# A change to a kernel

A Trainium2 kernel in raw Bass. Each change is traced through the code before it is run; then its result is given, and at the end why.

## The inputs

From the reference program:

~~~python
kernel_name = 'mk_prb_d1_jaxref_r8_b2efb3'
~~~

The reference program's inputs, by name, type and shape:

~~~text
L0_attn_x: float32 [8, 1024, 128]
L0_attn_ln_w: float32 [128]
L0_attn_ln_b: float32 [128]
L0_attn_W_in: float32 [772, 128]
L0_attn_conv_w: float32 [512, 4]
L0_attn_conv_b: float32 [512]
L0_attn_dt_bias: float32 [4]
L0_attn_A_log: float32 [4]
L0_attn_D: float32 [4]
L0_attn_rms_w: float32 [256]
L0_attn_W_out: float32 [128, 256]
L0_ffn_kernel_router_DE: float32 [128, 8]
L0_ffn_kernel_gating_EDF: float32 [8, 128, 256]
L0_ffn_kernel_up_EDF: float32 [8, 128, 256]
L0_ffn_kernel_down_EFD: float32 [8, 256, 128]
~~~

## The kernel

This version passes the check below. Parts that the changes do not touch are left out, as marked.

~~~python
from contextlib import ExitStack
import concourse.bass as bass
from concourse import mybir
F32 = mybir.dt.float32
F32R = mybir.dt.float32r
BF16 = mybir.dt.bfloat16
I32 = mybir.dt.int32
ALU = mybir.AluOpType
ACT = mybir.ActivationFunctionType
AX = mybir.AxisListType.X
P = 128
NB, SEQ, D = 8, 1024, 128
NT = NB * SEQ // P
NH, HD = 4, 64
DI = NH * HD
NS = 128
CONV = DI + 2 * NS
TAPS = 4
PADW = 4
SW = SEQ + PADW
GT = 512
GC = GT // P
NG = NB * SEQ // GT
SC = SEQ // P
NCT = CONV // P
NAT = NCT + DI // P
XT0, BT, CT, ZT0 = 0, 2, 3, 4
ORDER = (BT, CT, XT0, XT0 + 1, ZT0, ZT0 + 1)
HALO = TAPS - 1
E, F = 8, 256
K = 2
ROUTE = E + NH
PS = 2 * P
MP = K * NT * P // PS + E
ROW = D + 4
R = 4
EPS = 1e-5
EXP_FLOOR = -104.0
MASKED = -1.0e30
def program(nc, x, ln_w, ln_b, w_in_t, w_dt, conv_w, conv_b, dt_bias, a_log, d_skip, rms_w, w_out_t,
            router, gate_w, up_w, down_w, out):
    ctx = ExitStack()
    with ctx:
        def sb(name, shape, dt=F32):
            return ctx.enter_context(nc.sbuf_tensor(name, shape, dt))
        def sem(name):
            return ctx.enter_context(nc.semaphore(name))
        bank = [ctx.enter_context(nc.psum_tensor(f"bank{i}", [P, 512], F32)) for i in range(8)]
        slots_d = nc.dram_tensor("slots_d", (MP * PS, ROW), F32, kind="Internal").ap()
        moe_d = nc.dram_tensor("moe_d", (K * NT * P, D), F32, kind="Internal").ap()
        cs_d = nc.dram_tensor("cs_d", (2, NT * NH * P), F32, kind="Internal").ap()
        ncs_d = nc.dram_tensor("ncs_d", (2 * NH, NT, P), F32, kind="Internal").ap()
# ... lines 53 to 62 left out
        ident = sb("ident", [P, P])
# ... lines 64 to 93 left out
        b_sb = sb("b_sb", [P, 2, NS])
# ... lines 95 to 141 left out
        a_xn, a_tp, a_xt, a_xw, a_hi, a_lo, a_rt, a_rs = (sem(n) for n in (
            "a_xn", "a_tp", "a_xt", "a_xw", "a_hi", "a_lo", "a_rt", "a_rs"))
        a_exp, dabs, dexp, adt_done, cs_ps, cs_copied, e_done, dsub_done, csT_ps, csp_done = (sem(n) for n in (
            "a_exp", "dabs", "dexp", "adt_done", "cs_ps", "cs_copied", "e_done", "dsub_done", "csT_ps", "csp_done"))
        gap_done, gap_exp, oh_done, rank_ps, top2_done, top2_exp, dp_done, dp_exp, slots_done, eid_done = (
            sem(n) for n in ("gap_done", "gap_exp", "oh_done", "rank_ps", "top2_done", "top2_exp", "dp_done",
                             "dp_exp", "slots_done", "eid_done"))
        proj_ps, proj_done, halo_done, tap0_done, taps_done, silu_done, gate_silu = (sem(n) for n in (
            "proj_ps", "proj_done", "halo_done", "tap0_done", "taps_done", "silu_done", "gate_silu"))
        (dd_done, l_done, front_done, b_done, m_done, xdt_done, xde_done, mid_done, yo_done, y_done, keep_done,
         state_done, yt_done, skip_done, gate_done, sq_done, o_done, o_kept, row_done, xn_done) = (sem(n) for n in (
            "dd_done", "l_done", "front_done", "b_done", "m_done", "xdt_done", "xde_done", "mid_done", "yo_done",
            "y_done", "keep_done", "state_done", "yt_done", "skip_done", "gate_done", "sq_done", "o_done", "o_kept",
            "row_done", "xn_done"))
        (xt_done, xts_done, gu_done, silu_m, h_done, ht_done, hts_done, id_done, out_done, ym_done) = (
            sem(n) for n in ("xt_done", "xts_done", "gu_done", "silu_m", "h_done", "ht_done", "hts_done", "id_done",
                             "out_done", "ym_done"))
        ms_done, rms_sq, rms_done, resid_done, moe_sum, part_done, total_done = (sem(n) for n in (
            "ms_done", "rms_sq", "rms_done", "resid_done", "moe_sum", "part_done", "total_done"))
        def heads_b(t, n):
            return t[:, n, :].unsqueeze(2).broadcast_to([P, NH, HD])
        def by_head(t):
            return t.rearrange("p (h c) -> p h c", h=NH)
        def tile_ix(nn):
            return bass.ds(nn, 1)
        def heads_b2(t, nn):
            return t[:, tile_ix(nn), :].rearrange("p a h -> p (a h)").unsqueeze(2).broadcast_to([P, NH, HD])
        def store_sum(sp, k):
            sp.wait_ge(total_done, k + 1)
            o = (k % 2) * 3072
            sp.dma_start(out[:, 8 * k:8 * k + 8, :].rearrange("p t d -> p (t d)"), act[:, o:o + 1024])\
                .then_inc(st_sum[k % 2], 16)
        block = ctx.enter_context(nc.Block())
        def over_sequences(eng, body):
            body(0)
            with eng.Fori(1, NB - 1) as b:
                body(b)
            body(NB - 1)
        def over_pairs(eng, stages):
            lags = [lag for _, lag in stages]
            lo = 1 + -(-max(lags) // R)
            hi = (MP + min(lags)) // R
            def turn(m, checked):
                for r in range(R):
                    for fn, lag in stages:
                        if not checked or 0 <= m * R + r - lag < MP:
                            fn(m + (r - lag) // R, (r - lag) % R)
            for m in range(lo):
                turn(m, True)
            with eng.Fori(lo, hi) as m:
                turn(m, False)
            for m in range(hi, -(-(MP + max(lags)) // R)):
                turn(m, True)
        def is_first(m):
            return isinstance(m, int) and m <= 0
        def is_last(b):
            return isinstance(b, int) and b == NB - 1
        def group_act(g):
            return act[:, (g % 2) * NAT * GT:(g % 2 + 1) * NAT * GT].rearrange("p (t n) -> p t n", n=GT)
        def in_group(j):
            return slice((j % GC) * P, (j % GC + 1) * P)
        @block.sync
        def _(sp):
# ... lines 205 to 227 left out
            def dd_loads(b):
                for i in range(SC // 2):
                    if not (is_first(b) and i < 2):
                        sp.wait_ge(dd_done, b * SC + 2 * i - 2)
                    n = b * SC + 2 * i
                    sp.dma_start(dd_l[0:8, i % 2, :, :].bitcast(F32), ncs_d[:, bass.ds(n, 2), :])\
                        .then_inc(ld_dd[i % 2], 16)
                    sp.dma_start(dd_r[8:10, i % 2, :].bitcast(F32), cs_d[:, bass.ds(n * NH * P, 2 * NH * P)])\
                        .then_inc(ld_dd[i % 2], 16)
            over_sequences(sp, dd_loads)
            sp.wait_ge(gate_done, NT)
            sp.wait_ge(mid_done, NT)
            sp.dma_start(gu_sb.rearrange("p (e g f) -> p e g f", e=E, g=2)[:, :, 0, :],
                         gate_w.rearrange("e d f -> d e f")).then_inc(ld_moe_w, 16)
# ... lines 242 to 247 left out
            def slot_load(m, r):
                if not is_first(m):
                    sp.wait_ge(id_done, (m - 1) * R + r + 1)
                sp.dma_start(rows[:, r, :, :], slots_d[bass.ds((m * R + r) * PS, PS), :]
                             .rearrange("(p c) v -> p c v", c=2)).then_inc(ld_slot[r], 16)
# ... lines 253 to 272 left out
        def _(pool):
            n = [0]
            def chain(ins):
                n[0] += 1
                ins.then_inc(pool_chain, 1)
                pool.wait_ge(pool_chain, n[0])
# ... lines 279 to 301 left out
            chain(pool.iota(tokid, pattern=[[P, NT]], base=0, channel_multiplier=1))
            pool.tensor_copy(ident_b[:, :], ident[:, :]).then_inc(consts, 1)
            pool.wait_ge(norm_done, 2)
            pool.wait_ge(st_zero, 16 * 8)
            pool.wait_ge(slots_done, 1)
            def inputs_to_end(nn, u):
                pool.wait_ge(xdt_done, nn + 1)
                nc.gpsimd.tensor_tensor(by_head(xde[:, u, :]), by_head(xdt[:, u, :]), heads_b2(e_end, nn),
                                        ALU.mult).then_inc(xde_done, 1)
            def scatter(b, j):
                nn, r = b * SC + j, j % R
# ... lines 313 to 324 left out
                for c in range(K):
                    nc.gpsimd.indirect_dma_start(
                        out=slots_d, out_offset=bass.IndirectOffsetOnAxis(ap=slot_st[:, r, c:c + 1], axis=0),
                        in_=rows[:, r, c, :], in_offset=None).then_inc(scat[r], 16)
            def sequence(b):
                for j in range(SC):
                    nn = b * SC + j
                    if j:
                        pool.wait_ge(state_done, nn)
                        nc.gpsimd.tensor_tensor(by_head(state_k[:, :]), by_head(state[:, :]),
                                                heads_b2(e_tot, nn), ALU.mult).then_inc(keep_done, 1)
                    if not (is_last(b) and j == SC - 1):
                        inputs_to_end(nn + 1, (j + 1) % 2)
                    scatter(b, j)
            inputs_to_end(0, 0)
            over_sequences(pool, sequence)
            def moe_scatter(m, r):
                pool.wait_ge(id_done, m * R + r + 1)
                pool.wait_ge(ym_done, m * R + r + 1)
                pool.sem_inc(scatters, 1)
                for c in range(2):
                    nc.gpsimd.indirect_dma_start(
                        out=moe_d, out_offset=bass.IndirectOffsetOnAxis(ap=slot_st[:, r, c:c + 1], axis=0),
                        in_=ym[r][:, c * D:(c + 1) * D], in_offset=None,
                        bounds_check=K * NT * P - 1, oob_is_err=False).then_inc(st_moe[r], 16)
            over_pairs(pool, [(moe_scatter, 0)])
            for k in range(8):
# ... lines 352 to 356 left out
        def _(act_e):
            A = nc.scalar.activation
            n = [0]
            def chain(ins):
                n[0] += 1
                ins.then_inc(act_chain, 1)
                act_e.wait_ge(act_chain, n[0])
# ... lines 364 to 368 left out
            A(a_pos, alog_in, ACT.Exp).then_inc(a_exp, 1)
            A(w_hi[:, :], w_raw, ACT.Copy).then_inc(w_hi_done, 1)
            for i in range(2):
                A(wo_sb[:, i, :], wo_raw[:, i, :], ACT.Copy, scale=rms_c[:, i:i + 1]).then_inc(w_hi_done, 1)
            def group(it):
                for u in range(2):
                    g = it * 2 + u
                    act_e.wait_ge(a_tp, g + 1)
                    if not is_first(it):
                        act_e.wait_ge(a_rt, g - 1)
                        act_e.wait_ge(a_lo, g - 1)
                    A(xt_g[u], bank[u][:, :], ACT.Copy).then_inc(a_xt, 1)
                    A(xwf[u], bank[u][:, :], ACT.Identity, bias=lnb_c, scale=lnw_c).then_inc(a_xw, 1)
                    act_e.wait_ge(sq_q, 1)
                    act_e.wait_ge(a_xw, g + 1)
                    A(xw_hi[:, bass.ds(it * SW + PADW + u * GT, GT)], xwf[u], ACT.Copy).then_inc(a_hi, 1)
            group(0)
            with act_e.Fori(1, NB) as it:
# ... lines 387 to 403 left out
            act_e.wait_ge(eid_done, 1)
            def keep_proj(g6, i, par):
                act_e.wait_ge(proj_ps, g6 + i + 1)
                t = ORDER[i]
                A(proj[:, t, HALO:] if t < NCT else group_act(par)[:, t, :], bank[0][:, :], ACT.Copy)\
                    .then_inc(proj_done, 1)
            def tap0(g6, i, par):
                act_e.wait_ge(proj_done, g6 + i + 1)
                t = ORDER[i]
                A(group_act(par)[:, t, :], proj[:, t, HALO:], ACT.Identity, bias=cb_c[:, t:t + 1],
                  scale=taps[:, t, HALO:]).then_inc(tap0_done, 1)
            def halo(g, par):
                src = proj[:, :, GT:] if par else xw_hi[:, 0:HALO].bitcast(F32).unsqueeze(1).broadcast_to([P, NCT, HALO])
                A(proj[:, :, 0:HALO], src, ACT.Copy).then_inc(halo_done, 1)
                act_e.wait_ge(halo_done, g + 1)
            def silu(g, par):
                act_e.wait_ge(taps_done, (g + 1) * NCT * HALO)
                act_e.wait_ge(proj_done, (g + 1) * NAT)
                conv, gate = (act[:, (par * NAT + t) * GT:(par * NAT + t + n) * GT]
                              for t, n in ((0, NCT), (NCT, NAT - NCT)))
                A(conv, conv, ACT.Silu).then_inc(silu_done, 1)
                A(gate, gate, ACT.Silu).then_inc(gate_silu, 1)
            def decays(nn, u):
                act_e.wait_ge(dd_done, nn + 1)
                A(l_sb[:, u, :], bank[2][:, :], ACT.Exp).then_inc(l_done, 1)
            halo(0, 0)
            for i in range(NAT):
                keep_proj(0, i, 0)
                if i < NCT:
                    tap0(0, i, 0)
            silu(0, 0)
            decays(0, 0)
            def row(nn, r, uses):
                act_e.wait_ge(norm_done, 2)
                if uses is not None:
                    act_e.wait_ge(scat[r], 16 * K * uses)
                t = tile_ix(nn)
                A(rows[:, r, 0, 0:D], x_sb[:, t, :].rearrange("p a d -> p (a d)"), ACT.Identity,
                  bias=nmr1[:, t], scale=r1[:, t]).then_inc(xn_done, 1)
            def keep_out(nn):
                act_e.wait_ge(norm_done, 2)
                act_e.wait_ge(o_done, nn + 1)
                act_e.wait_ge(xn_done, nn + 1)
                A(x_sb[:, tile_ix(nn), :].rearrange("p a d -> p (a d)"), bank[7][:, 0:D], ACT.Copy)
                A(ssq[:, tile_ix(nn)], bank[7][:, D:D + 1], ACT.Copy).then_inc(o_kept, 1)
            def square(nn, u):
                act_e.wait_ge(gate_done, nn + 1)
                A(sq[:, u, :], yg[:, u, :], ACT.Square).then_inc(sq_done, 1)
            def sequence(b):
                first, last = is_first(b), is_last(b)
                for j in range(SC):
                    nn, q, g = b * SC + j, j % GC, j // GC
                    more = not (last and g == 1)
                    nxt, g6 = b * 2 + g + 1, (b * 2 + g + 1) * NAT
                    if not (last and j == SC - 1):
                        decays(nn + 1, (j + 1) % 2)
                    if more and q == 0:
                        halo(nxt, 1 - g)
                    if more and q < 3:
                        keep_proj(g6, 2 * q, 1 - g)
                    if more and q == 0:
                        tap0(g6, 0, 1 - g)
                    if more and q == 3:
                        silu(nxt, 1 - g)
                    if not (first and j < 4):
                        keep_out(nn - 4)
                    if not (first and j < 2):
                        square(nn - 2, j % 2)
                    if more and q == 1:
                        tap0(g6, 2, 1 - g)
                    row(nn, j % R, None if first and j < R else b * 2 + j // R)
                    if more and q < 3:
                        keep_proj(g6, 2 * q + 1, 1 - g)
                    if more and q < 2:
                        tap0(g6, 2 * q + 1, 1 - g)
            over_sequences(act_e, sequence)
            keep_out(NT - 4)
            keep_out(NT - 3)
            for n_ in (NT - 2, NT - 1):
                square(n_, n_ % 2)
            for n_ in (NT - 2, NT - 1):
                keep_out(n_)
            act_e.wait_ge(ms_done, 1)
            A(t_b, t_a, ACT.Sqrt).then_inc(rms_sq, 1)
            def silu_pair(m, r):
                act_e.wait_ge(gu_done, m * R + r + 1)
                for c in range(2):
                    a = A(l_sb[:, r % 2, c * F:(c + 1) * F], bank[2 + 2 * (r % 2) + c][:, 0:F], ACT.Silu)
                a.then_inc(silu_m, 1)
            def hidden_keep(m, r):
                act_e.wait_ge(ht_done, m * R + r + 1)
                A(ht[r % 2], bank[6 + r % 2][:, :], ACT.Copy).then_inc(hts_done, 1)
            over_pairs(act_e, [(silu_pair, 1), (hidden_keep, 2)])
            act_e.wait_ge(rms_done, 1)
            for k in range(8):
                act_e.wait_ge(ld_sum[k % 2], 48 * (k // 2 + 1))
                for i in range(8):
                    t, o = 8 * k + i, (k % 2) * 3072 + i * D
                    A(act[:, o:o + D], act[:, o:o + D], ACT.Identity, bias=nmr1[:, t:t + 1],
                      scale=r12[:, t:t + 1]).then_inc(resid_done, 1)
        @block.tensor
        def _(pe):
            mm = nc.tensor.matmul
            pe.wait_ge(lnb_done, 1)
            mm(bank[7][:, 0:NH], lnb_b[:, :], wdt_sb[:, :], start=True, stop=True).then_inc(dtb_ps, 1)
            pe.wait_ge(wdt_done, 1)
            pe.wait_ge(consts, 2)
            def group(it):
                for u in range(2):
                    g = it * 2 + u
                    for i in range(4):
                        pe.wait_ge(a_xn, g * 4 + i + 1)
                        if i == 0 and not is_first(it):
                            pe.wait_ge(a_xt, g - 1)
                            pe.wait_ge(a_xw, g - 1)
# ... lines 519 to 535 left out
            csf = cs_sb[:, :, :].rearrange("p t h -> p (t h)")
            nc.tensor.transpose(bank[6][:, 0:P], csf[:, 0:P], ident[:, :])
            nc.tensor.transpose(bank[6][:, P:2 * P], csf[:, P:2 * P], ident[:, :]).then_inc(csT_ps, 1)
            pe.wait_ge(oh_done, 1)
            ohf = oh_b.rearrange("p t e -> p (t e)")
# ... lines 541 to 544 left out
            for done in (a_hi, a_xt, a_xw, a_rs):
                pe.wait_ge(done, NG)
            pe.wait_ge(a_lo, NG)
            def project(b, half, g6, i):
                if not (isinstance(g6, int) and g6 + i < 1):
                    pe.wait_ge(proj_done, g6 + i)
                t = ORDER[i]
                c = slice(DI + t * P, DI + (t + 1) * P) if t < NCT else slice((t - NCT) * P, (t - NCT + 1) * P)
                for a, (w, v) in enumerate(((w_hi, xw_hi), (w_hi, xw_lo), (w_lo, xw_hi))):
                    m = mm(bank[0][:, :], w[:, c], v[:, bass.ds(b * SW + PADW + half * GT, GT)], start=(a == 0),
                           stop=(a == 2))
                m.then_inc(proj_ps, 1)
            def exponents(b, j):
                nn, pr, o = b * SC + j, (j // 2) % 2, j % 2
                pe.wait_ge(ld_dd[pr], 32 * (b * 2 + j // 4 + 1))
                if not (is_first(b) and j < 1):
                    pe.wait_ge(l_done, nn)
                mm(bank[2][:, :], dd_l[:, pr, o, :], dd_r[:, pr, o * NH * P:(o + 1) * NH * P], start=True, stop=False)
                mm(bank[2][:, :], ident_b[:, :], mask_b[:, :].unsqueeze(1).broadcast_to([P, NH, P]),
                   start=False, stop=True).then_inc(dd_done, 1)
            def front(b, j):
                if j % GC == 0:
                    pe.wait_ge(silu_done, b * 2 + j // GC + 1)
                ab, cs, fb = group_act(j // GC), in_group(j), bank[3 + j % 2]
                mm(fb[:, 0:P], ab[:, BT, cs], ab[:, CT, cs], start=True, stop=True)
                for i, t in enumerate((XT0, XT0 + 1, BT)):
                    tp = nc.tensor.transpose(fb[:, (i + 1) * P:(i + 2) * P], ab[:, t, cs], ident[:, :])
                tp.then_inc(front_done, 1)
            def middle(b, j):
                nn, u = b * SC + j, j % 2
                if is_first(b) and j < 1:
                    pe.wait_ge(m_done, 1)
                else:
                    pe.wait_ge(y_done, nn)
                pe.wait_ge(xde_done, nn + 1)
                for h in range(NH):
                    mm(bank[5][:, h * HD:(h + 1) * HD], m_sb[:, u, h * P:(h + 1) * P],
                       xdt[:, u, h * HD:(h + 1) * HD], start=True, stop=True)
                if j:
                    mm(bank[5][:, DI:2 * DI], group_act(j // GC)[:, CT, in_group(j)], state[:, :], start=True, stop=True)
                mm(bank[6][:, 0:DI], b_sb[:, u, :], xde[:, u, :], start=True, stop=True).then_inc(mid_done, 1)
            def turn_y(nn, u, early):
                pe.wait_ge(y_done, nn + 1)
                if not early:
                    pe.wait_ge(skip_done, nn)
                for c in range(2):
                    tp = nc.tensor.transpose(bank[1][:, c * P:(c + 1) * P], y_sb[:, u, c * P:(c + 1) * P], ident[:, :])
                tp.then_inc(yt_done, 1)
            def project_out(nn, u, early):
                pe.wait_ge(sq_done, nn + 1)
                if not early:
                    pe.wait_ge(o_kept, nn)
                for c in range(2):
                    mm(bank[7][:, 0:D], yg[:, u, c * P:(c + 1) * P], wo_sb[:, c, :], start=(c == 0), stop=(c == 1))
                for c in range(2):
                    m = mm(bank[7][:, D:D + 1], sq[:, u, c * P:(c + 1) * P], ones[:, 0:1], start=(c == 0),
                           stop=(c == 1))
                m.then_inc(o_done, 1)
            pe.wait_ge(e_done, 2)
            pe.wait_ge(csp_done, 4)
            for i in range(NAT):
                project(0, 0, 0, i)
            exponents(0, 0)
            front(0, 0)
            def sequence(b):
                first, last = is_first(b), is_last(b)
                for j in range(SC):
                    nn, q, g = b * SC + j, j % GC, j // GC
                    ahead = not (last and j == SC - 1)
                    more = not (last and g == 1) and q < 3
                    nxt = (b if g == 0 else b + 1), 1 - g, (b * 2 + g + 1) * NAT
                    if ahead:
                        exponents(b, j + 1)
                    if ahead and q < 3:
                        front(b, j + 1)
                    if more:
                        project(*nxt, 2 * q)
                    if not (first and j < 3):
                        project_out(nn - 3, (j - 3) % 2, first and j < 4)
                    middle(b, j)
                    if not (first and j < 1):
                        turn_y(nn - 1, (j - 1) % 2, first and j < 2)
                    if more:
                        project(*nxt, 2 * q + 1)
                    if ahead and q == 3:
                        front(b, j + 1)
            over_sequences(pe, sequence)
            project_out(NT - 3, (NT - 3) % 2, False)
            turn_y(NT - 1, (NT - 1) % 2, False)
            project_out(NT - 2, (NT - 2) % 2, False)
            project_out(NT - 1, (NT - 1) % 2, False)
            pe.wait_ge(o_kept, NT)
            pe.wait_ge(ld_moe_w, 48)
            def expert(m, r):
                return pe.value_load(eid[0:1, bass.ds(m * R + r, 1)], min_val=0, max_val=E - 1)
            def gate_up(m, r):
                ex = expert(m, r)
                pe.wait_ge(xts_done, m * R + r + 1)
                for c in range(2):
                    gu = mm(bank[2 + 2 * (r % 2) + c][:, :], xdt[:, r % 2, c * P:(c + 1) * P],
                            gu_sb[:, bass.ds(ex * (2 * F), 2 * F)], start=True, stop=True)
                gu.then_inc(gu_done, 1)
            def turn_x(m, r):
                pe.wait_ge(ld_slot[r], 16 * (m + 1))
                for c in range(2):
                    tp = nc.tensor.transpose(bank[0][:, c * P:(c + 1) * P], rows[:, r, c, 0:D], ident[:, :])
                tp.then_inc(xt_done, 1)
            def turn_h(m, r):
                pe.wait_ge(h_done, m * R + r + 1)
                for i in range(4):
                    tp = nc.tensor.transpose(bank[6 + r % 2][:, i * P:(i + 1) * P], m_sb[:, r % 2, i * P:(i + 1) * P],
                                             ident[:, :])
                tp.then_inc(ht_done, 1)
            def down(m, r):
                ex = expert(m, r)
                pe.wait_ge(hts_done, m * R + r + 1)
                if not (is_first(m) and r < 1):
                    pe.wait_ge(ym_done, m * R + r)
                for c in range(2):
                    for f in range(2):
                        o = mm(bank[1][:, c * D:(c + 1) * D], ht[r % 2][:, (2 * c + f) * P:(2 * c + f + 1) * P],
                               dn_sb[:, bass.ds(ex * (2 * D) + f * D, D)], start=(f == 0), stop=(f == 1))
                o.then_inc(out_done, 1)
            over_pairs(pe, [(gate_up, 1), (turn_x, 0), (turn_h, 2), (down, 3)])
        @block.vector
        def _(dve):
            V = nc.vector
            n = [0]
            def chain(ins):
                n[0] += 1
                ins.then_inc(dve_chain, 1)
                dve.wait_ge(dve_chain, n[0])
# ... lines 677 to 691 left out
            chain(V.tensor_scalar(var, var, 1.0 / D, None, ALU.mult))
            V.tensor_scalar(t_a, var, EPS, None, ALU.add).then_inc(var_done, 1)
            dve.wait_ge(sq_r1, 1)
            chain(V.reciprocal(r1, t_b))
            chain(V.tensor_tensor(t_b, r1, r1, ALU.mult))
            chain(V.tensor_tensor(t_b, t_b, var, ALU.mult))
            V.tensor_scalar(q_in, t_b, EPS, None, ALU.add).then_inc(q_done, 1)
            dve.wait_ge(sq_q, 1)
            chain(V.reciprocal(r12, sq2))
# ... lines 701 to 704 left out
            chain(V.memset(lnb_b[:, :], 1.0))
            V.tensor_scalar(lnb_b[:, :], lnb_b[:, :], lnb_c, None, ALU.mult).then_inc(lnb_done, 1)
            V.tensor_scalar(rdt_w[:, E:ROUTE], wdt_sb[:, :], lnw_c, None, ALU.mult).then_inc(wdt_done, 1)
            dve.wait_ge(a_exp, 1)
            chain(V.tensor_scalar(a_neg, a_pos, -1.0, None, ALU.mult))
# ... lines 710 to 714 left out
            for i in range(2):
                for a in range(2):
                    last = V.tensor_copy(dd_r[0:8, i, a * NH * P:(a + 1) * NH * P], ddr0[0:8, :])
            last.then_inc(wdve_done, 1)
            V.tensor_copy(rev, rev_i)
            V.tensor_copy(iota_f, iota_r)
# ... lines 721 to 723 left out
            def norm_group(it, u):
                g = it * 2 + u
                if not is_first(it):
                    dve.wait_ge(a_tp, g - 1)
                for i in range(4):
                    t = bass.ds(it * 8 + u * 4 + i, 1)
                    V.tensor_scalar(xn2[u][:, i * P:(i + 1) * P], x_sb[:, t, :].rearrange("p a d -> p (a d)"),
                                    nm[:, t], r12[:, t], ALU.add, ALU.mult).then_inc(a_xn, 1)
            def low_part(it, u):
                g = it * 2 + u
                dve.wait_ge(a_hi, g + 1)
                c = bass.ds(it * SW + PADW + u * GT, GT)
                V.tensor_tensor(xw_lo[:, c], xwf[u], xw_hi[:, c].bitcast(F32), ALU.subtract).then_inc(a_lo, 1)
                dve.wait_ge(a_rt, g + 1)
                V.tensor_copy(route_sb[:, bass.ds(g * 4, 4), :],
                              bank[4 + u][:, 0:4 * ROUTE].rearrange("p (t c) -> p t c", c=ROUTE)).then_inc(a_rs, 1)
# ... lines 740 to 746 left out
            low_part(NB - 1, 1)
            dve.wait_ge(a_rs, NG)
            def over_tok(c):
                return c.unsqueeze(1).broadcast_to([P, NT, NH])
# ... lines 751 to 772 left out
            chain(V.tensor_tensor(th[3], th[5], cs_sb[:, :, :], ALU.subtract))
            V.tensor_scalar(th[3], th[3], 0.0, None, ALU.min).then_inc(dsub_done, 1)
            dve.wait_ge(csT_ps, 1)
            tp = bank[6][:, 0:2 * P].rearrange("p (k l) -> p k l", k=2)
            hi, lo, nhi, nlo = (csp[:, i, :, :] for i in range(4))
            V.tensor_copy(hi, tp).then_inc(csp_done, 1)
            dve.wait_ge(csp_done, 1)
            V.tensor_tensor(lo, tp, hi.bitcast(F32), ALU.subtract).then_inc(csp_done, 1)
            dve.wait_ge(csp_done, 2)
            V.tensor_scalar(nhi, hi.bitcast(F32), -1.0, None, ALU.mult).then_inc(csp_done, 1)
            V.tensor_scalar(nlo, lo.bitcast(F32), -1.0, None, ALU.mult).then_inc(csp_done, 1)
            def over_e(c):
                return c.unsqueeze(2).broadcast_to([P, NT, E])
            def over_t(c):
                return c.unsqueeze(1).broadcast_to([P, NT, E])
# ... lines 788 to 790 left out
            chain(V.tensor_tensor(gap, lg, over_e(tv[0]), ALU.subtract))
            V.tensor_scalar(gap, gap, EXP_FLOOR, None, ALU.max).then_inc(gap_done, 1)
            dve.wait_ge(gap_done, 1)
            chain(V.scalar_tensor_tensor(out=pick, in0=gap, scalar=0.0, in1=over_t(rev), op0=ALU.is_ge,
# ... lines 795 to 822 left out
            chain(V.tensor_tensor(pos, pos, cnt, ALU.subtract))
            chain(V.tensor_scalar(cnt_i, incl[:, NT - 1, :], float(PS - 1), None, ALU.add))
            chain(V.tensor_scalar(cnt_i, cnt_i, PS.bit_length() - 1, None, ALU.arith_shift_right))
            chain(V.tensor_copy(ntl, cnt_i))
            chain(V.memset(base, 0.0))
            for e in range(1, E):
                chain(V.tensor_tensor(base[:, e:e + 1], base[:, e - 1:e], ntl[:, e - 1:e], ALU.add))
            chain(V.tensor_scalar(base_s, base, float(PS), None, ALU.mult))
            chain(V.tensor_tensor(pos, pos, over_t(base_s), ALU.add))
            for c, oh in enumerate((oh0, oh1)):
                chain(V.tensor_tensor(pick, oh, pos, ALU.mult))
                chain(V.tensor_reduce(tv[8], pick, AX, ALU.add))
                chain(V.tensor_copy(slot_i[:, :, c], tv[8]))
            dve.wait_ge(dp_exp, 1)
            chain(V.tensor_scalar(tv[8], tv[7], 1.0, None, ALU.add))
            chain(V.reciprocal(tv[9], tv[8]))
            chain(V.tensor_tensor(meta[:, :, 1, 1], tv[7], tv[9], ALU.mult))
            V.tensor_copy(meta[:, :, 0, 1], tv[9]).then_inc(slots_done, 1)
            chain(V.memset(eid_f[0:1, :], 0.0))
            for e in range(1, E):
                chain(V.scalar_tensor_tensor(out=eid_f[0:1, :], in0=iota_f[0:1, :], scalar=base[0:1, e:e + 1],
                                             in1=eid_f[0:1, :], op0=ALU.is_ge, op1=ALU.add))
            V.tensor_copy(eid[:, :], eid_f[0:1, :]).then_inc(eid_done, 1)
            dve.wait_ge(e_done, 3)
            def other_taps(g, i, par, ks=range(HALO)):
                t = ORDER[i]
                dve.wait_ge(tap0_done, g * NCT + i + 1)
                for k in ks:
                    if k:
                        dve.wait_ge(taps_done, (g * NCT + i) * HALO + k)
                    V.scalar_tensor_tensor(out=group_act(par)[:, t, :], in0=proj[:, t, k:k + GT],
                                           scalar=taps[:, t, k:k + 1], in1=group_act(par)[:, t, :],
                                           op0=ALU.mult, op1=ALU.add).then_inc(taps_done, 1)
            def by_token(b, j):
                nn, u = b * SC + j, j % 2
                fb = bank[3 + u]
                dve.wait_ge(front_done, nn + 1)
                V.tensor_tensor(by_head(xdt[:, u, :]), by_head(fb[:, P:P + DI]), heads_b2(dts, nn),
                                ALU.mult).then_inc(xdt_done, 1)
                V.tensor_copy(b_sb[:, u, :], fb[:, 3 * P:4 * P]).then_inc(b_done, 1)
                dve.wait_ge(l_done, nn + 1)
                V.tensor_tensor(m_sb[:, u, :].rearrange("p (h l) -> p h l", h=NH),
                                l_sb[:, u, :].rearrange("p (h l) -> p h l", h=NH),
                                fb[:, 0:P].unsqueeze(1).broadcast_to([P, NH, P]), ALU.mult).then_inc(m_done, 1)
            def outputs(b, j):
                nn, u, later = b * SC + j, j % 2, b * (SC - 1) + j
                dve.wait_ge(mid_done, nn + 1)
                if j:
                    if not (is_first(b) and j == 1):
                        dve.wait_ge(y_done, nn)
                    V.tensor_tensor(by_head(yo_sb[:, :]), by_head(bank[5][:, DI:2 * DI]), heads_b2(e_cs, nn),
                                    ALU.mult).then_inc(yo_done, 1)
                    dve.wait_ge(keep_done, later)
                    V.tensor_tensor(state[:, :], state_k[:, :], bank[6][:, 0:DI], ALU.add).then_inc(state_done, 1)
                    dve.wait_ge(yo_done, later)
                    V.tensor_tensor(y_sb[:, u, :], yo_sb[:, :], bank[5][:, 0:DI], ALU.add).then_inc(y_done, 1)
                else:
                    V.tensor_copy(state[:, :], bank[6][:, 0:DI]).then_inc(state_done, 1)
                    V.tensor_copy(y_sb[:, u, :], bank[5][:, 0:DI]).then_inc(y_done, 1)
            def skip_gate(nn, j, group):
                ab, cs, u = group_act(j // GC), in_group(j), j % 2
                dve.wait_ge(yt_done, nn + 1)
                if not (isinstance(nn, int) and nn < 1):
                    dve.wait_ge(gate_done, nn)
                for c in range(2):
                    sk = V.scalar_tensor_tensor(out=yd_sb[:, c * P:(c + 1) * P], in0=ab[:, XT0 + c, cs],
                                                scalar=ds_c[:, c:c + 1], in1=bank[1][:, c * P:(c + 1) * P],
                                                op0=ALU.mult, op1=ALU.add)
                sk.then_inc(skip_done, 1)
                dve.wait_ge(skip_done, nn + 1)
                if j % GC == 0:
                    dve.wait_ge(gate_silu, group + 1)
                V.tensor_tensor(yg[:, u, :].rearrange("p (c l) -> p c l", c=2),
                                yd_sb[:, :].rearrange("p (c l) -> p c l", c=2), ab[:, ZT0:ZT0 + 2, cs],
                                ALU.mult).then_inc(gate_done, 1)
            for i in range(NCT):
                other_taps(0, i, 0)
            by_token(0, 0)
            def sequence(b):
                first, last = is_first(b), is_last(b)
                for j in range(SC):
                    nn, q, g = b * SC + j, j % GC, j // GC
                    more = not (last and g == 1)
                    nxt = b * 2 + g + 1
                    if j:
                        outputs(b, j - 1)
                    elif not first:
                        outputs(b - 1, SC - 1)
                    if not (first and j < 2):
                        skip_gate(nn - 2, (j - 2) % SC, b * 2 + (j - 2) // GC)
                    if more and q == 1:
                        other_taps(nxt, 1, 1 - g)
                    if more and q == 2:
                        other_taps(nxt, 2, 1 - g, (2,))
                    if not (last and j == SC - 1):
                        by_token(b, j + 1)
                    if more and q == 0:
                        other_taps(nxt, 0, 1 - g)
                    if more and q == 1:
                        other_taps(nxt, 2, 1 - g, (0, 1))
                    if more and q == 2:
                        other_taps(nxt, 3, 1 - g)
            over_sequences(dve, sequence)
            outputs(NB - 1, SC - 1)
            skip_gate(NT - 2, SC - 2, NG - 1)
            skip_gate(NT - 1, SC - 1, NG - 1)
            dve.wait_ge(o_kept, NT)
            V.tensor_scalar(t_a, ssq, 1.0 / DI, EPS, ALU.mult, ALU.add).then_inc(ms_done, 1)
            dve.wait_ge(rms_sq, 1)
            chain(V.reciprocal(var, t_b))
            V.tensor_scalar(r12, r1, 1.0, None, ALU.add).then_inc(rms_done, 1)
            for r in range(R):
                dve.wait_ge(scat[r], 16 * K * NT // R)
            def x_keep(m, r):
                dve.wait_ge(xt_done, m * R + r + 1)
                V.tensor_copy(xdt[:, r % 2, :], bank[0][:, 0:PS]).then_inc(xts_done, 1)
            def destination(m, r):
                if not is_first(m):
                    dve.wait_ge(st_moe[r], 16 * 2 * m)
                V.tensor_copy(slot_st[:, r, :], rows[:, r, :, D]).then_inc(id_done, 1)
            def hidden(m, r):
                dve.wait_ge(silu_m, m * R + r + 1)
                for c in range(2):
                    h = V.scalar_tensor_tensor(out=m_sb[:, r % 2, c * F:(c + 1) * F],
                                               in0=l_sb[:, r % 2, c * F:(c + 1) * F],
                                               scalar=rows[:, r, c, D + 1:D + 2],
                                               in1=bank[2 + 2 * (r % 2) + c][:, F:2 * F], op0=ALU.mult, op1=ALU.mult)
                h.then_inc(h_done, 1)
            def y_keep(m, r):
                dve.wait_ge(out_done, m * R + r + 1)
                V.tensor_copy(ym[r], bank[1][:, 0:2 * D]).then_inc(ym_done, 1)
# ... lines 954 to 966 left out
def kernel(**inputs):
# ... lines 968 to 993 left out
    for name, v in arrays.items():
        v = np.ascontiguousarray(v)
        feeds[f"in_{name}"] = v
        args.append(nc.dram_tensor(f"in_{name}", v.shape, mybir.dt.from_np(v.dtype), kind="ExternalInput").ap())
    args.append(nc.dram_tensor("out_0", (P, NT, D), F32, kind="ExternalOutput").ap())
# ... lines 999 to 1003 left out
~~~

## The check

Each version is built for the chip and then run in the instruction-level simulator with its race detector on. The run must end, and the outputs must be finite and agree with the reference within bounds. A version can fail by a data race, a semaphore race, a deadlock, NaN or inf, wrong values, a read of memory that it has not written, or a refusal by the build. The simulator fills memory that was never written with NaN and refuses most reads of bytes that still belong to an earlier tile. The race detector takes semaphore waits and drains, with what follows from them, as order. Queue order serves between TensorE's matmuls and transposes, except in the row-tile case below; on another engine it does not order a compute instruction's write after an earlier compute instruction's read, whatever the distance. It also counts as data races, when nothing orders them, two engines on one PSUM bank and 32-partition quadrant, reads included; two matmuls from different row tiles of one tiling mode into one bank and quadrant; and two Pool instructions in which different Q7 cores both read or both write the same 16 partitions, the cores being counted from each operand's start partition. A wait on an engine's compute instruction covers its earlier compute instructions. Most reads of SBUF or PSUM bytes last written under another tensor's name are refused, padding included.

## Change 1, to the kernel above

~~~diff
--- before.py
+++ after.py
@@ -148,9 +148,9 @@
                              "dp_exp", "slots_done", "eid_done"))
         proj_ps, proj_done, halo_done, tap0_done, taps_done, silu_done, gate_silu = (sem(n) for n in (
             "proj_ps", "proj_done", "halo_done", "tap0_done", "taps_done", "silu_done", "gate_silu"))
-        (dd_done, l_done, front_done, b_done, m_done, xdt_done, xde_done, mid_done, yo_done, y_done, keep_done,
+        (dd_done, l_done, front_done, bt_done, b_done, m_done, xdt_done, xde_done, mid_done, yo_done, y_done, keep_done,
          state_done, yt_done, skip_done, gate_done, sq_done, o_done, o_kept, row_done, xn_done) = (sem(n) for n in (
-            "dd_done", "l_done", "front_done", "b_done", "m_done", "xdt_done", "xde_done", "mid_done", "yo_done",
+            "dd_done", "l_done", "front_done", "bt_done", "b_done", "m_done", "xdt_done", "xde_done", "mid_done", "yo_done",
             "y_done", "keep_done", "state_done", "yt_done", "skip_done", "gate_done", "sq_done", "o_done", "o_kept",
             "row_done", "xn_done"))
         (xt_done, xts_done, gu_done, silu_m, h_done, ht_done, hts_done, id_done, out_done, ym_done) = (
@@ -426,6 +426,9 @@
             def decays(nn, u):
                 act_e.wait_ge(dd_done, nn + 1)
                 A(l_sb[:, u, :], bank[2][:, :], ACT.Exp).then_inc(l_done, 1)
+            def keep_b(nn, u):
+                act_e.wait_ge(bt_done, nn + 1)
+                A(b_sb[:, u, :], bank[7][:, 2 * P:3 * P], ACT.Copy).then_inc(b_done, 1)
             halo(0, 0)
             for i in range(NAT):
                 keep_proj(0, i, 0)
@@ -433,6 +436,7 @@
                     tap0(0, i, 0)
             silu(0, 0)
             decays(0, 0)
+            keep_b(0, 0)
             def row(nn, r, uses):
                 act_e.wait_ge(norm_done, 2)
                 if uses is not None:
@@ -455,8 +459,12 @@
                     nn, q, g = b * SC + j, j % GC, j // GC
                     more = not (last and g == 1)
                     nxt, g6 = b * 2 + g + 1, (b * 2 + g + 1) * NAT
+                    if q and not (first and j < 4):
+                        keep_out(nn - 4)
                     if not (last and j == SC - 1):
                         decays(nn + 1, (j + 1) % 2)
+                        if q < 3:
+                            keep_b(nn + 1, (j + 1) % 2)
                     if more and q == 0:
                         halo(nxt, 1 - g)
                     if more and q < 3:
@@ -465,8 +473,6 @@
                         tap0(g6, 0, 1 - g)
                     if more and q == 3:
                         silu(nxt, 1 - g)
-                    if not (first and j < 4):
-                        keep_out(nn - 4)
                     if not (first and j < 2):
                         square(nn - 2, j % 2)
                     if more and q == 1:
@@ -476,8 +482,11 @@
                         keep_proj(g6, 2 * q + 1, 1 - g)
                     if more and q < 2:
                         tap0(g6, 2 * q + 1, 1 - g)
+                    if q == 3:
+                        keep_out(nn - 3)
+                    if q == 3 and not (last and j == SC - 1):
+                        keep_b(nn + 1, (j + 1) % 2)
             over_sequences(act_e, sequence)
-            keep_out(NT - 4)
             keep_out(NT - 3)
             for n_ in (NT - 2, NT - 1):
                 square(n_, n_ % 2)
@@ -567,9 +576,14 @@
                     pe.wait_ge(silu_done, b * 2 + j // GC + 1)
                 ab, cs, fb = group_act(j // GC), in_group(j), bank[3 + j % 2]
                 mm(fb[:, 0:P], ab[:, BT, cs], ab[:, CT, cs], start=True, stop=True)
-                for i, t in enumerate((XT0, XT0 + 1, BT)):
+                for i, t in enumerate((XT0, XT0 + 1)):
                     tp = nc.tensor.transpose(fb[:, (i + 1) * P:(i + 2) * P], ab[:, t, cs], ident[:, :])
                 tp.then_inc(front_done, 1)
+                if j % GC == 1 or is_first(b) and 0 < j < 4:
+                    pe.wait_ge(b_done, b * SC + j)
+                elif not (is_first(b) and j < 1):
+                    pe.wait_ge(o_kept, b * SC + j - (4 if j % GC else 3))
+                nc.tensor.transpose(bank[7][:, 2 * P:3 * P], ab[:, BT, cs], ident[:, :]).then_inc(bt_done, 1)
             def middle(b, j):
                 nn, u = b * SC + j, j % 2
                 if is_first(b) and j < 1:
@@ -577,6 +591,7 @@
                 else:
                     pe.wait_ge(y_done, nn)
                 pe.wait_ge(xde_done, nn + 1)
+                pe.wait_ge(b_done, nn + 1)
                 for h in range(NH):
                     mm(bank[5][:, h * HD:(h + 1) * HD], m_sb[:, u, h * P:(h + 1) * P],
                        xdt[:, u, h * HD:(h + 1) * HD], start=True, stop=True)
@@ -590,10 +605,11 @@
                 for c in range(2):
                     tp = nc.tensor.transpose(bank[1][:, c * P:(c + 1) * P], y_sb[:, u, c * P:(c + 1) * P], ident[:, :])
                 tp.then_inc(yt_done, 1)
-            def project_out(nn, u, early):
+            def project_out(nn, u, early, kept_b):
                 pe.wait_ge(sq_done, nn + 1)
                 if not early:
                     pe.wait_ge(o_kept, nn)
+                pe.wait_ge(b_done, kept_b)
                 for c in range(2):
                     mm(bank[7][:, 0:D], yg[:, u, c * P:(c + 1) * P], wo_sb[:, c, :], start=(c == 0), stop=(c == 1))
                 for c in range(2):
@@ -620,7 +636,7 @@
                     if more:
                         project(*nxt, 2 * q)
                     if not (first and j < 3):
-                        project_out(nn - 3, (j - 3) % 2, first and j < 4)
+                        project_out(nn - 3, (j - 3) % 2, first and j < 4, nn + (2 if ahead and q < 3 else 1))
                     middle(b, j)
                     if not (first and j < 1):
                         turn_y(nn - 1, (j - 1) % 2, first and j < 2)
@@ -629,10 +645,10 @@
                     if ahead and q == 3:
                         front(b, j + 1)
             over_sequences(pe, sequence)
-            project_out(NT - 3, (NT - 3) % 2, False)
+            project_out(NT - 3, (NT - 3) % 2, False, NT)
             turn_y(NT - 1, (NT - 1) % 2, False)
-            project_out(NT - 2, (NT - 2) % 2, False)
-            project_out(NT - 1, (NT - 1) % 2, False)
+            project_out(NT - 2, (NT - 2) % 2, False, NT)
+            project_out(NT - 1, (NT - 1) % 2, False, NT)
             pe.wait_ge(o_kept, NT)
             pe.wait_ge(ld_moe_w, 48)
             def expert(m, r):
@@ -844,22 +860,24 @@
                                              in1=eid_f[0:1, :], op0=ALU.is_ge, op1=ALU.add))
             V.tensor_copy(eid[:, :], eid_f[0:1, :]).then_inc(eid_done, 1)
             dve.wait_ge(e_done, 3)
-            def other_taps(g, i, par, ks=range(HALO)):
-                t = ORDER[i]
-                dve.wait_ge(tap0_done, g * NCT + i + 1)
-                for k in ks:
+            def other_taps(g, par, lo, hi):
+                for n_ in range(lo, hi):
+                    i, k = divmod(n_, HALO)
+                    t = ORDER[i]
                     if k:
-                        dve.wait_ge(taps_done, (g * NCT + i) * HALO + k)
+                        dve.wait_ge(taps_done, g * NCT * HALO + n_)
+                    else:
+                        dve.wait_ge(tap0_done, g * NCT + i + 1)
                     V.scalar_tensor_tensor(out=group_act(par)[:, t, :], in0=proj[:, t, k:k + GT],
                                            scalar=taps[:, t, k:k + 1], in1=group_act(par)[:, t, :],
                                            op0=ALU.mult, op1=ALU.add).then_inc(taps_done, 1)
-            def by_token(b, j):
+            def by_token(b, j, fill):
                 nn, u = b * SC + j, j % 2
                 fb = bank[3 + u]
                 dve.wait_ge(front_done, nn + 1)
                 V.tensor_tensor(by_head(xdt[:, u, :]), by_head(fb[:, P:P + DI]), heads_b2(dts, nn),
                                 ALU.mult).then_inc(xdt_done, 1)
-                V.tensor_copy(b_sb[:, u, :], fb[:, 3 * P:4 * P]).then_inc(b_done, 1)
+                fill()
                 dve.wait_ge(l_done, nn + 1)
                 V.tensor_tensor(m_sb[:, u, :].rearrange("p (h l) -> p h l", h=NH),
                                 l_sb[:, u, :].rearrange("p (h l) -> p h l", h=NH),
@@ -879,8 +897,8 @@
                 else:
                     V.tensor_copy(state[:, :], bank[6][:, 0:DI]).then_inc(state_done, 1)
                     V.tensor_copy(y_sb[:, u, :], bank[5][:, 0:DI]).then_inc(y_done, 1)
-            def skip_gate(nn, j, group):
-                ab, cs, u = group_act(j // GC), in_group(j), j % 2
+            def skip(nn, j):
+                ab, cs = group_act(j // GC), in_group(j)
                 dve.wait_ge(yt_done, nn + 1)
                 if not (isinstance(nn, int) and nn < 1):
                     dve.wait_ge(gate_done, nn)
@@ -889,43 +907,45 @@
                                                 scalar=ds_c[:, c:c + 1], in1=bank[1][:, c * P:(c + 1) * P],
                                                 op0=ALU.mult, op1=ALU.add)
                 sk.then_inc(skip_done, 1)
+            def gate(nn, j, group):
+                ab, cs, u = group_act(j // GC), in_group(j), j % 2
                 dve.wait_ge(skip_done, nn + 1)
                 if j % GC == 0:
                     dve.wait_ge(gate_silu, group + 1)
                 V.tensor_tensor(yg[:, u, :].rearrange("p (c l) -> p c l", c=2),
                                 yd_sb[:, :].rearrange("p (c l) -> p c l", c=2), ab[:, ZT0:ZT0 + 2, cs],
                                 ALU.mult).then_inc(gate_done, 1)
-            for i in range(NCT):
-                other_taps(0, i, 0)
-            by_token(0, 0)
+            FILL = (((0, 0), (0, 0), (0, 1), (1, 3)),
+                    ((3, 4), (4, 5), (5, 6), (6, 7)),
+                    ((7, 8), (8, 9), (9, 10), (10, 12)),
+                    ((0, 0),) * 4)
+            other_taps(0, 0, 0, NCT * HALO)
+            by_token(0, 0, lambda: None)
             def sequence(b):
                 first, last = is_first(b), is_last(b)
                 for j in range(SC):
                     nn, q, g = b * SC + j, j % GC, j // GC
-                    more = not (last and g == 1)
-                    nxt = b * 2 + g + 1
+                    def fill(place):
+                        if not (last and g == 1):
+                            other_taps(b * 2 + g + 1, 1 - g, *FILL[q][place])
                     if j:
                         outputs(b, j - 1)
                     elif not first:
                         outputs(b - 1, SC - 1)
                     if not (first and j < 2):
-                        skip_gate(nn - 2, (j - 2) % SC, b * 2 + (j - 2) // GC)
-                    if more and q == 1:
-                        other_taps(nxt, 1, 1 - g)
-                    if more and q == 2:
-                        other_taps(nxt, 2, 1 - g, (2,))
+                        skip(nn - 2, (j - 2) % SC)
+                    fill(0)
+                    if not (first and j < 2):
+                        gate(nn - 2, (j - 2) % SC, b * 2 + (j - 2) // GC)
+                    fill(1)
                     if not (last and j == SC - 1):
-                        by_token(b, j + 1)
-                    if more and q == 0:
-                        other_taps(nxt, 0, 1 - g)
-                    if more and q == 1:
-                        other_taps(nxt, 2, 1 - g, (0, 1))
-                    if more and q == 2:
-                        other_taps(nxt, 3, 1 - g)
+                        by_token(b, j + 1, lambda: fill(2))
+                    fill(3)
             over_sequences(dve, sequence)
             outputs(NB - 1, SC - 1)
-            skip_gate(NT - 2, SC - 2, NG - 1)
-            skip_gate(NT - 1, SC - 1, NG - 1)
+            for n_ in (NT - 2, NT - 1):
+                skip(n_, n_ % SC)
+                gate(n_, n_ % SC, NG - 1)
             dve.wait_ge(o_kept, NT)
             V.tensor_scalar(t_a, ssq, 1.0 / DI, EPS, ALU.mult, ALU.add).then_inc(ms_done, 1)
             dve.wait_ge(rms_sq, 1)
~~~

### Trace

1. Hunks in order.
- Semaphores: adds `bt_done` in the same place in names and strings.
- ACT: `keep_b` copies bank 7 columns 256:384 to `b_sb`, incrementing `b_done`; called once before the loop and once per trip. `keep_out` moves to the start of the trip for q=1..3, plus a `keep_out(nn - 3)` at the end of q=3; the tail `keep_out(NT - 4)` goes.
- PE: the B transpose leaves bank 3/4 for bank 7, with new waits; `middle` waits `b_done`; `project_out` gains `kept_b`.
- DVE: the `b_sb` copy goes; taps are cut into ranges by `FILL`; `skip_gate` splits into `skip` and `gate`; the fill is called inside `by_token`.

2. Do the `keep_out` calls still cover 0..63 in order? First sequence: j=3 ends with `keep_out(0)`; j=4 has q=0, none; j=5, 6, 7 start with 1, 2, 3, and j=7 ends with 4. Next, nn=9, 10, 11 give 5, 6, 7 and nn=11 ends with 8. At nn=63 the start gives 59 and the end 60; the tail gives 61, then 62 and 63. Complete, so the removed tail call is accounted for.

3. Bank 7 holds both B transposes and output projections, so every PE write must follow the ACT read of the previous content. PE order from nn=3: PO(0), B(4); nn=4: B(5), PO(1); nn=5: B(6), PO(2); nn=6: B(7), PO(3); nn=7: PO(4), B(8).
- B(4): `o_kept >= 4-3 = 1`, so PO(0) has been read.
- B(5): j%4=1, `b_done >= 5`, so B(4) has been read.
- PO(1): `kept_b = 4+2 = 6`, so B(5) has been read.
- B(6): `o_kept >= 6-4 = 2`; PO(2): `b_done >= 7`; B(7): `o_kept >= 3`; PO(3): `b_done >= 8`.
- PO(4), q=3: `o_kept >= 4`. B(8): `o_kept >= 5`. B(9): `b_done >= 9`.
Each wait names the immediately preceding read. The Trainium skill's PSUM page says the rule is per bank and quadrant, not per address, and this chain satisfies it.

4. First and last trips. B(1), B(2), B(3) wait `b_done` 1, 2, 3 through `is_first(b) and 0 < j < 4`; PO(0) at nn=3 waits `b_done >= 4`. At nn=62, `kept_b` is 64; at nn=63 `ahead` is false, giving 64; the tail uses NT=64, and 64 `keep_b` calls exist (index 0 to 63). The expert phase reuses bank 7 after `pe.wait_ge(o_kept, NT)`. No gap.

5. B(0) takes no new wait; is an older read of bank 7 open? `dtb_ps` was written there, and its reader is in left-out lines. But `front(0)` waits `silu_done >= 1`; that silu waits `taps_done` 12 from DVE, and those taps follow the whole DVE setup in its program. An ACT reader would itself precede the silu. A wait on an engine's compute instruction covers its earlier compute instructions, so either reader is finished.

6. Do ACT and PE wait in a ring? ACT at nn=7: `keep_out(3)` needs PO(3) from PE's nn=6; `decays(8)`; silu; `square(5)`; row; `keep_out(4)`; `keep_b(8)`. PE at nn=7: `exponents(8)`, PO(4) needing `sq_done` 5 (square(4), ACT nn=6), `o_kept` 4 and `b_done` 8 (`keep_b(7)`, ACT nn=6), then `middle(7)`, `turn_y(6)`, `front(8)` needing silu and `o_kept` 5. ACT's order is PO(4) then B(8), as on PE.
At q=0, nn=4: ACT does `keep_b(5)` before `halo` and `keep_proj`; PE issues B(5) before `project`, and B(5) needs only `keep_b(4)`, already at the end of ACT's nn=3. PO(1) needs `o_kept` 1, also from nn=3. At q=1, B(6) needs `keep_out(1)`, first on ACT's nn=5, and that needs PO(1) from PE's nn=4. No ring.

7. Does DVE's tap order stall anyone? Ranges: q=0 gives 0, then 1,2; q=1 gives 3, 4, 5, 6; q=2 gives 7, 8, 9, 10,11: all twelve once. Tap 0 sits inside `by_token` at q=0 and needs `tap0(g6,0)`, hence `project(...,0)`, issued before PE's `middle` of that trip; no dependence on the pending `m_sb`. Tap 3 at q=1 needs `tap0` 1 from ACT's q=0 end, fed by a `project` after `middle(4)` and `turn_y(3)`, whose `outputs(3)` and `skip(2)` came at the start of DVE's trip. Tap 6 needs `tap0` 2 after `square(nn-2)`; `gate(nn-2)` comes before place 3. Tap 9 at q=2 needs `tap0` 3 of q=1. Silu at q=3 then gets all 12. It advances.

8. Tap dependencies: `taps_done >= g*12 + n_` for k=1,2 means all earlier taps complete; k=0 waits `tap0_done >= g*4+i+1`. The closures run at once, so `q`, `g` are current.

9. `b_sb` overwrite: `keep_b(nn+1)` rewrites the half read by `middle(nn-1)`. It waits `bt_done >= nn+2`, set by a transpose issued on PE after `middle(nn-1)`; the covering rule closes it. The read in `middle` waits `b_done >= nn+1`.

10. Does moving `keep_out` expose `sq`? `square(nn-2)` overwrites what PO(nn-4) read. For q=1..3 `keep_out(nn-4)` precedes it in the trip; for q=0 it ended the trip before, having waited `o_done`. In the tail, `keep_out(61)` precedes both squares. `yg` is written by `gate(nn-2)` after `outputs(nn-1)` waited `mid_done >= nn`, and that `middle` follows PO(nn-4). Closed.

11. Conv buffers: the B transpose reads BT of a parity; its next `tap0` writer waits a `proj_ps` from PE issued after that transpose (B(3) at nn=2, project for group 2 at nn=4). XT rewrites at q=1 follow `square(nn-2)`, so `gate` and `skip` of the old group are done. ZT rewrites at q=2 follow the q=1 square.

12. Banks 3/4: `front_done` now fires on the XT1 transpose; columns 384:512 have no reader left before the expert phase. Rewriting the bank at `front(j+1)` follows `middle(j-1)`, whose `y_done` or `m_done` wait covers DVE's `by_token(j-1)`. `yd_sb` keeps `skip_done` before `gate` and `gate_done` before the next `skip`.

13. Operands: ACT reading PSUM fp32 into `b_sb` is legal; columns 256:384 fit the bank. Clearing written-bits by a transpose cannot hurt a projection, because both accumulations of `project_out` are consecutive on PE with no transpose between.

14. Forecast: no fault was found. The riskiest access is the transpose into bank 7 at group edges, closed by `pe.wait_ge(o_kept, b * SC + j - (4 if j % GC else 3))` together with the `b_done` branch. The remaining doubt lies in left-out setup lines. It should pass.

Verdict before the run: it passes the check (chance of passing: 91 in 100).

### Result

The version passed the check.

## Why change 1 passed

A near version failed with a data race:

~~~text
PsumBankConflict: PSUM bank conflict (core 0): PE WRITE(bank7) and the earlier Activation READ(bank7) both use PSUM bank 7, partitions 0-31, and nothing orders them: the earlier instruction is Activation instruction #76 and engine PE is only synchronized with Activation instructions through #75.
Prior Instruction I-1216 : ACT Activation wait:S[bt_done]>=1 out=[dt.float32@b_sb_set:[[256, 128], [1, 128]]] in=[dt.float32@bank7_set+256:[[512, 128], [1, 128]], 0, 1, 0] func=ActivationFunctionType.Copy  update:S[b_done]++1
[cut]
~~~

From that version to this one:

~~~diff
--- before.py
+++ after.py
@@ -460,5 +460,5 @@
                     more = not (last and g == 1)
                     nxt, g6 = b * 2 + g + 1, (b * 2 + g + 1) * NAT
-                    if not (first and j < 4):
+                    if q and not (first and j < 4):
                         keep_out(nn - 4)
                     if not (last and j == SC - 1):
@@ -483,8 +483,9 @@
                     if more and q < 2:
                         tap0(g6, 2 * q + 1, 1 - g)
+                    if q == 3:
+                        keep_out(nn - 3)
                     if q == 3 and not (last and j == SC - 1):
                         keep_b(nn + 1, (j + 1) % 2)
             over_sequences(act_e, sequence)
-            keep_out(NT - 4)
             keep_out(NT - 3)
             for n_ in (NT - 2, NT - 1):
@@ -579,6 +580,8 @@
                     tp = nc.tensor.transpose(fb[:, (i + 1) * P:(i + 2) * P], ab[:, t, cs], ident[:, :])
                 tp.then_inc(front_done, 1)
-                if not (is_first(b) and j < 5):
-                    pe.wait_ge(o_kept, b * SC + j - 4)
+                if j % GC == 1 or is_first(b) and 0 < j < 4:
+                    pe.wait_ge(b_done, b * SC + j)
+                elif not (is_first(b) and j < 1):
+                    pe.wait_ge(o_kept, b * SC + j - (4 if j % GC else 3))
                 nc.tensor.transpose(bank[7][:, 2 * P:3 * P], ab[:, BT, cs], ident[:, :]).then_inc(bt_done, 1)
             def middle(b, j):
~~~

The riskiest spot is the second use of `bank[7][:, 2 * P:3 * P]`. PE issues `front(0, 1)` before `middle(0, 0)`, so `middle`'s own `pe.wait_ge(b_done, nn + 1)` comes too late to hold B(1) back until `keep_b(0, 0)` has read B(0). The line that holds it is `pe.wait_ge(b_done, b * SC + j)` under `j % GC == 1 or is_first(b) and 0 < j < 4`: for j=1 it waits for `b_done` 1.

The near version had only `if not (is_first(b) and j < 5)` before the `o_kept` wait, so B(1) met no wait there. Its message names as earlier instruction the ACT copy that waits `bt_done` >= 1 and raises `b_done`, which is `keep_b(0, 0)`, with PE synchronized only through #75, one short. The PE instruction is cut; it must be the B(1) transpose, the only PE write to bank 7 between B(0) and `middle(0, 0)`, which waits for `b_done` 1.

From the first projection up to the expert phase, bank 7 takes B transposes and projections in turn, save for runs of one kind at group edges (B(4), B(5); PO(3), PO(4)) and at the end, and each PE write waits for the ACT read before it: a projection through `kept_b` or, after another projection, through the `o_kept` wait in `project_out`; a transpose through `o_kept` with 3 or 4 subtracted or, where `j % GC == 1`, through `b_done`.

The deciding rule comes from the check, the message and the skill's PSUM page: TensorE writing a bank and quadrant that ScalarE reads must be ordered, whatever the columns.

On a chip. No chip run of this version is shown, and a pass in the simulator leaves that open.

The trace in hindsight. The forecast was right. Steps 3 and 4 decided it; step 4 names the exact wait that the near version lacked: B(1), B(2), B(3) wait for `b_done` 1, 2, 3.

Step 1 is false in "once per trip": the trip for nn=63 calls no `keep_b`, so there is 1 call before the loop and 63 in it. Step 4 has the right total of 64.

Step 5 reasons about a reader of the `dtb_ps` result that stands in left-out lines. The pass settles for the checker that B(0) meets no unordered earlier access. It also settles the possible ring of step 6, the tap order of step 7 and the buffer reuse of steps 9 to 12, in the simulator.

To carry over. When a second kind of result is moved into a PSUM bank already used by another, list the PE writes to that bank in issue order and check that each waits for the other engine's read just before it, the first reuse included, where a first-trip exemption can remove the wait.
